# A change to a kernel

A Trainium2 kernel in raw Bass. Each change is traced through the code before it is run; then its result is given, and at the end why.

## The kernel

This version passes the check below. Parts that the changes do not touch are left out, as marked.

~~~python
from contextlib import ExitStack
import concourse.bass as bass
from concourse import mybir
ALU = mybir.AluOpType
ACT = mybir.ActivationFunctionType
F32 = mybir.dt.float32
I32 = mybir.dt.int32
U32 = mybir.dt.uint32
P = 128
Q = 4
EPS = 1e-5
GATE_EPS = 1e-8
RING = 12
DECAYS = 3
BANKS = 3
U_RING = 6
POOL_SETS = [[2, 5], [1, 3, 5, 7], [1, 3, 5, 7], [0, 2, 3, 5, 6]]
def flamingo(nc, x, ctx_t, g_xattn, g_ffn, in_w_t, conv_w, conv_b, x_w_t, dt_w_t, dt_b, a_log, d_skip,
             router_t, u_w, v_w, attr_t, attr_w, out):
    B, L, E = x.shape
    DM = ctx_t.shape[1]
    KD = DM // P
    DR = dt_w_t.shape[0]
    NS = a_log.shape[1]
    S = router_t.shape[1]
    R = u_w.shape[1] // S
    AD = attr_t.shape[0]
    TAPS = conv_w.shape[1]
    BROW = 32
    PAIRS = NS // 2
    TILES = B * Q
    BLOCKS = B * Q
    H = L // 2
    PHASE = [(b, k, 0, L) for b in range(B - 1) for k in range(Q)]
    PHASE += [(B - 1, k, c0, H) for c0 in (0, H) for k in range(Q)]
    F = len(PHASE)
    LAST = F - 1
    SPLIT = Q * (B - 1)
    EARLY = TILES - 2
    assert L == E == Q * P and S * R == Q * P and TAPS == 4 and NS == 16
    def rows_ready(T):
        return Q * (T // Q + 1) if T < EARLY else F
    def pool_pairs(b):
        return POOL_SETS[b]
    def pe_pairs(b):
        return [p for p in range(PAIRS) if p not in POOL_SETS[b]]
    def by_act(b, p):
        return b > 0 and p == pe_pairs(b)[-1]
    def on_pool(f, n):
        return n // 2 in POOL_SETS[PHASE[f][0]]
    def on_dve(f, n):
        return f == 0 and n < 2
    PE_TILES = [(f, n) for f in range(F) for n in range(NS) if not on_pool(f, n) and not on_dve(f, n)]
    POOL_TILES = [(f, p) for f in range(F) for p in pool_pairs(PHASE[f][0])]
    DIAGONALS = [(0, p) for p in pe_pairs(0)[1:] + [0]]
# ... lines 56 to 58 left out
    PE_LAST = dict(PE_TILES)
    def position(tile):
        return NS * tile[0] + tile[1]
    def first_phase(b):
        return PHASE.index((b, 0, 0, L if b + 1 < B else H))
    PAIRS_BY_DVE = [(LAST, 7)]
    PAIRS_BY_DVE += [(f, p) for f in range(SPLIT, F) for p in (1, 4)]
    PAIRS_BY_DVE += [(f, 1) for f in range(Q - 1, SPLIT)] + [(f, 5) for f in range(Q - 1, SPLIT, Q)]
    C_BY_DVE = [(f, n) for f in range(F) for n in range(NS) if (f, n // 2) in PAIRS_BY_DVE]
    C_BY_POOL = [(f, p) for f in range(F) for p in range(PAIRS) if (f, p) not in PAIRS_BY_DVE]
# ... lines 69 to 72 left out
    STATS = {}
    for T in range(EARLY):
        STATS.setdefault(rows_ready(T) + (0, 0, 1, 2)[T % Q] if rows_ready(T) < F else rows_ready(T), []).append(T)
    TURN = {}
    def pass_through(kind, i):
        TURN[kind, i] = len(TURN)
# ... lines 79 to 93 left out
    HELD = {11: [0, 1], 12: [2, 3], 13: [4, 5], 14: [6], 15: [7]}
    with ExitStack() as ctx:
        def sb(name, shape, dt=F32):
            return ctx.enter_context(nc.sbuf_tensor(name, shape, dt))
        def psum(name, shape):
            return ctx.enter_context(nc.psum_tensor(name, shape, F32))
        def sem(name):
            return ctx.enter_context(nc.semaphore(name))
        ident = sb("ident", [P, P])
        iota_i = sb("iota_i", [P, S], I32)
        iota_f = sb("iota_f", [P, S])
        eps_c = sb("eps_c", [P, Q])
        minus_half = sb("minus_half", [P, Q])
        half = sb("half", [P, Q])
        table = sb("table", [P, 1])
        a_neg = sb("a_neg", [P, Q, NS])
        cw = sb("cw", [P, Q, TAPS])
        cb = sb("cb", [P, Q])
        dsk = sb("dsk", [P, Q])
        w_small = sb("w_small", [P, Q, BROW + 2 * NS])
        w_in = sb("w_in", [P, KD, E])
# ... lines 115 to 119 left out
        aw = sb("aw", [P, S])
# ... lines 121 to 165 left out
        bc_rows = nc.dram_tensor("bc_rows", [B * 2 * NS, L], F32).ap()
# ... lines 167 to 174 left out
        s_conv = sem("conv_weights_loaded")
# ... lines 176 to 184 left out
        po_k = sem("pool_constants")
        ve_k = sem("dve_constants")
        ac_k = sem("act_constants")
# ... lines 188 to 193 left out
        pe_skip = sem("pe_d_u_turned")
        pe_y = sem("pe_y_added")
        pe_sc = sem("pe_scores")
        pe_hu = sem("pe_hu")
        pe_v = sem("pe_v")
        ac_cv = sem("act_conv_started")
        ac_th = sem("act_tanh_v")
        ac_xd = sem("act_small_copied")
        ac_sp = sem("act_softplus")
        ac_turn = sem("act_turn_copied")
        ac_da = sem("act_decay")
        ac_diag = sem("act_diagonals")
        ac_z = sem("act_z")
# ... lines 207 to 211 left out
        ve_tap = sem("dve_taps")
        ve_u = sem("dve_u")
# ... lines 214 to 234 left out
        def conv_bank(q):
            return bank_open[q] if q < 5 else p_pr
        def conv_v(q):
            return x2[:, q // Q, q % Q, :] if q < 5 else vsp[:, :]
        def close_place(T, which):
            return c_bc[:, Q * which + T % Q, :]
        def h_of(T):
            return h[:, :] if T < EARLY else close_place(T, 0)
        def ht_of(T):
            return h_t[:, :, :] if T < EARLY else close_place(T, 1).rearrange("p (k m) -> p k m", m=P)
        def hug_of(T):
            return hug[:, :] if T < EARLY else close_place(T, 2)
        def hugt_of(T):
            return hug_t[:, :, :] if T < EARLY else close_place(T, 3).rearrange("p (k m) -> p k m", m=P)
        def ot_of(T):
            return ot[:, :] if T < EARLY else state[:, T % Q, :]
        p_y_rows = p_y[:, :, :].rearrange("p t m -> p (t m)")
# ... lines 252 to 255 left out
        def v_bank(T):
            return v_close.get(T, p_v)
        def hu_bank(T):
            return hu_close.get(T, p_f)
        def last_bank(cols):
            return p_v if cols.start == 0 else p_pr
        def sc_bank(T):
            return sc_close.get(T, p_f)
        def turn_bank(kind, i):
            if kind in ("h", "hug") and i in turn_close:
                return turn_close[i][:, :].rearrange("p (t m) -> p t m", m=P)
            return p_tr
        def x2_of(T):
            return x2[:, T // Q % 2, T % Q, :]
        def slot(g):
            return state[:, g % RING, :]
        def diagonals_of(p):
            return pair_b[:, p, :].rearrange("p (n t m) -> p n t m", n=2, m=P)
        def rows_of_b(p):
            return pair_b[:, p, :].rearrange("p (n l) -> p n l", n=2)
        def broadcasts_of_b(b, p):
            return sum(p in pool_pairs(a) for a in range(b + 1)) + (p == 0)
        ZOPS = 6
        FOPS = 3
        GOPS = 9
        def wait_for_bank(eng, g):
            if g >= BANKS:
                tile = ((g - BANKS) // NS, (g - BANKS) % NS)
                if tile in kept_by_dve:
                    eng.wait_ge(ve_kept, kept_by_dve[tile] + 1)
                if tile in c_by_dve:
                    eng.wait_ge(ve_cs, c_by_dve[tile] + 1)
                else:
                    eng.wait_ge(ve_scan, g - BANKS + 1)
        def wait_for_du(eng, f):
            if f:
                eng.wait_ge(po_du, f)
            else:
                eng.wait_ge(ve_du, 1)
        block = ctx.enter_context(nc.Block())
        @block.sync
        def _(eng):
            def load_ctx(b):
                eng.dma_start(cx[:, :, :], ctx_t[b].rearrange("(k p) l -> p k l", p=P)).then_inc(s_cx, 16)
            def load_x(b, k):
                eng.dma_start(xs[:, b % 2, k, :], x[b, k * P:(k + 1) * P, :]).then_inc(s_x[b % 2][k], 16)
            def store_bc(b):
                eng.wait_ge(ac_xd, b + 1)
                eng.dma_start(bc_rows[b * 2 * NS:(b + 1) * 2 * NS, :], xd[BROW:BROW + 2 * NS, :]).then_inc(s_cst, 16)
                eng.wait_ge(s_cst, 16 * (b + 1))
            def broadcast(b, row, dest):
                rows = bc_rows[b * 2 * NS + row:b * 2 * NS + row + 2, :].rearrange("a l -> (a l)")
                return eng.dma_start(dest.rearrange("p a l -> p (a l)"), rows.partition_broadcast(P))
            def broadcast_b(b, p):
                if b:
                    before = first_phase(b) - 1
                    if p in pool_pairs(b - 1):
                        eng.wait_ge(po_dbu, by_pool[before, p] + 1)
                    else:
                        eng.wait_ge(pe_dbu, by_pe[before, 2 * p + 1] + 1)
                broadcast(b, 2 * p, rows_of_b(p)).then_inc(s_bbc[p], 16)
            def broadcast_c(b, p):
                if b:
                    before = first_phase(b) - 1
                    if (before, p) in c_by_pool:
                        eng.wait_ge(po_cs, c_by_pool[before, p] + 1)
                    else:
                        eng.wait_ge(ve_cs, c_by_dve[before, 2 * p + 1] + 1)
                broadcast(b, NS + 2 * p, c_bc[:, 2 * p:2 * p + 2, :]).then_inc(s_cbc[p], 16)
            def store_out(T):
                eng.wait_ge(ac_out, T + 1)
                if T < TILES - 1:
                    eng.dma_start(out_rows[T * P:(T + 1) * P, :], ot_of(T)).then_inc(s_out, 16)
                else:
                    eng.dma_start(out_rows[T * P:(T + 1) * P, 0:H], ot_of(T)[:, 0:H]).then_inc(s_out, 16)
                    eng.wait_ge(ac_out, T + 2)
                    eng.dma_start(out_rows[T * P:(T + 1) * P, H:E], ot_of(T)[:, H:E]).then_inc(s_out, 16)
# ... lines 333 to 335 left out
            eng.dma_start(w_in[:, :, P:], by_rows[:, :, P:]).then_inc(s_rest, 16)
            eng.dma_start(cw[:, :, :], conv_w.rearrange("(c p) k -> p c k", p=P)).then_inc(s_conv, 16)
            with nc.allow_non_contiguous_dma(reason="one number for each channel"):
                eng.dma_start(cb[:, :], conv_b.rearrange("(c p) -> p c", p=P)).then_inc(s_conv, 16)
                eng.dma_start(dsk[:, :], d_skip.rearrange("(c p) -> p c", p=P)).then_inc(s_second, 16)
            by_channel = x_w_t.rearrange("(c p) k -> p c k", p=P)
# ... lines 342 to 350 left out
                eng.dma_start(gx[:, :], g_xattn.partition_broadcast(P)).then_inc(s_w, 16)
                eng.dma_start(gf[:, :], g_ffn.partition_broadcast(P)).then_inc(s_w, 16)
            for k in range(Q):
                load_x(0, k)
            eng.wait_ge(pe_in, Q)
            load_ctx(1)
            for k in range(Q):
                load_x(1, k)
            eng.dma_start(u_sb[:, :, :], u_w.rearrange("(c p) n -> p c n", p=P)).then_inc(s_uv, 16)
            store_bc(0)
            broadcast_b(0, 0)
            broadcast_c(0, 0)
            broadcast_b(0, 2)
            broadcast_c(0, 1)
            broadcast_c(0, 2)
            broadcast_b(0, 5)
            for p in range(3, PAIRS):
                broadcast_c(0, p)
            eng.dma_start(v_sb[:, :, :], v_w.rearrange("(c p) n -> p c n", p=P)).then_inc(s_uv, 16)
            for f in range(F):
                b, k, c0, w = PHASE[f]
                turning = k == Q - 1 and b + 1 < B
                if k == 3 and b + 2 < B:
                    eng.wait_ge(pe_in, Q * (b + 2))
# ... lines 375 to 399 left out
        def _(eng):
            eng.memset(w_small[:, :, DR:BROW], 0.0).then_inc(po_k, 1)
            eng.memset(ident[:, :], 0.0).then_inc(po_k, 1)
            eng.memset(one_row[:, :], 0.0).then_inc(po_k, 1)
            eng.memset(eps_c[:, :], EPS).then_inc(po_k, 1)
            eng.memset(minus_half[:, :], -0.5).then_inc(po_k, 1)
            eng.memset(half[:, :], 0.5).then_inc(po_k, 1)
            eng.iota(iota_i[:, :], [[1, S]], base=0, channel_multiplier=0).then_inc(po_k, 1)
            eng.wait_ge(po_k, 7)
            eng.affine_select(out=ident[:, :], in_=ident[:, :], compare_op=ALU.not_equal, fill=1.0, base=0,
                              pattern=[[-1, P]], channel_multiplier=1).then_inc(po_k, 1)
            eng.affine_select(out=one_row[:, :], in_=one_row[:, :], compare_op=ALU.not_equal, fill=1.0, base=-DR,
                              pattern=[[0, 1]], channel_multiplier=1).then_inc(po_k, 1)
            def diagonals(b, i):
                p = pe_pairs(b)[i]
# ... lines 415 to 431 left out
            def times_u(f):
                b, k, c0, w = PHASE[f]
                eng.wait_ge(ve_dl, f + 1)
                eng.wait_ge(pe_turn, TURN["du", f - 1] + 1)
                eng.wait_ge(po_dbu, by_pool[f, pool_pairs(b)[0]])
                if f == 1:
                    eng.wait_ge(ve_dbu, 2)
                eng.tensor_tensor(du[:, 0:w], delta[:, f % 2, 0:w], u[:, (Q * b + k) % U_RING, c0:c0 + w],
                                  ALU.mult).then_inc(po_du, 1)
# ... lines 441 to 482 left out
            def scale_of_f(T):
                i = T % Q
                eng.wait_ge(ve_fs, FOPS * T + 3)
                if T >= Q:
                    eng.wait_ge(ac_h, T - Q + 1)
                eng.tensor_tensor(fr[:, i, 0:1], fmv[:, i, 1:2], minus_half[:, 0:1], ALU.pow).then_inc(po_fs, 1)
                eng.wait_ge(po_fs, 2 * T + 1)
                eng.tensor_scalar(fr[:, i, 1:2], fmv[:, i, 0:1], fr[:, i, 0:1], -1.0, ALU.mult, ALU.mult).then_inc(po_fs, 1)
# ... lines 491 to 556 left out
        def _(eng):
            def in_projection(q):
                b, e = q // Q, q % Q
                eng.wait_ge(s_cx, 16 * (b + 1))
                if q == 1:
                    eng.wait_ge(s_rest, 16)
                if q >= 5:
                    eng.wait_ge(ve_dl, q - 3)
                for k in range(KD):
                    mm = eng.matmul(conv_bank(q)[:, :], w_in[:, k, e * P:(e + 1) * P], cx[:, k, :],
                                    start=(k == 0), stop=(k == KD - 1))
                mm.then_inc(pe_in, 1)
            def small_projection(b, blocks):
                for k in blocks:
                    eng.wait_ge(ve_u, Q * b + Q if b else k + 1)
                    mm = eng.matmul(p_pr[0:BROW + 2 * NS, :], w_small[:, k, :], u[:, (Q * b + k) % U_RING, :],
                                    start=(k == 0), stop=(k == Q - 1))
                if Q - 1 in blocks:
                    mm.then_inc(pe_xd, 1)
            def dt_projection(f):
                b, e, c0, w = PHASE[f]
                eng.wait_ge(ac_xd, b + 1)
                if f:
                    eng.wait_ge(ve_dl, f)
                if f > 1:
                    eng.wait_ge(ve_u, min(f + Q, BLOCKS))
                eng.matmul(p_pr[:, 0:w], w_dt[:, e * P:(e + 1) * P], xd[0:DR + 1, c0:c0 + w],
                           start=True, stop=True).then_inc(pe_dt, 1)
            def bank_free(kind, i):
                if kind in ("h", "hug") and i in turn_close:
                    if kind == "hug":
                        eng.wait_ge(ac_turn, TURN["h", i] + 1)
                    else:
                        eng.wait_ge(ve_scan, NS * F)
                elif kind == "hug" and i == EARLY:
                    eng.wait_ge(ac_turn, TURN["h", i] + 1)
                elif TURN[kind, i]:
                    eng.wait_ge(ac_turn, TURN[kind, i])
            def turn_b(b):
                eng.wait_ge(ac_xd, b + 1)
                bank_free("b", b)
                for t in range(Q):
                    mm = eng.transpose(p_tr[:, t, 0:NS], xd[BROW:BROW + NS, t * P:(t + 1) * P],
                                       ident[BROW:BROW + NS, BROW:BROW + NS])
                mm.then_inc(pe_turn, 1)
            def turn(kind, i, source, blocks=Q):
                bank_free(kind, i)
                for k in range(blocks):
                    mm = eng.transpose(turn_bank(kind, i)[:, k, :], source[:, k * P:(k + 1) * P], ident[:, :])
                mm.then_inc(pe_turn, 1)
            def turn_du(f):
                wait_for_du(eng, f)
                turn("du", f, du[:, :], PHASE[f][3] // P)
            def turn_sz(f):
                eng.wait_ge(ve_sz, f + 1)
                turn("sz", f, zh[:, :], PHASE[f][3] // P)
            def turn_h(T):
                eng.wait_ge(ac_h, T + 1)
                turn("h", T, h_of(T))
            def turn_gated(T):
                eng.wait_ge(ve_hug, T + 1)
                turn("hug", T, hug_of(T))
# ... lines 619 to 634 left out
                mm.then_inc(pe_dbu, 1)
            def skip(f):
                eng.wait_ge(ac_skip, f + 1)
                if f:
                    eng.wait_ge(ve_x2, 2 * f)
                else:
                    eng.wait_ge(ac_k, 4)
                for t in range(PHASE[f][3] // P):
                    mm = eng.matmul(p_y[:, t, :], skipped[:, t * P:(t + 1) * P], ident[:, :], is_transpose=True,
                                    start=(t == 0), stop=False)
                mm.then_inc(pe_skip, 1)
            def add_y(f, n):
                if (f, n) in c_by_dve:
                    eng.wait_ge(ve_cs, c_by_dve[f, n] + 1)
                else:
                    eng.wait_ge(po_cs, c_by_pool[f, n // 2] + 1)
                blocks = PHASE[f][3] // P
                for t in range(blocks):
                    mm = eng.matmul(p_y[:, t, :], slot(NS * f + n)[:, t * P:(t + 1) * P], ident[:, :], is_transpose=True,
                                    start=False, stop=(n == NS - 1 and t == blocks - 1))
                mm.then_inc(pe_y, 1)
            def scores(T):
                eng.wait_ge(ac_turn, TURN["h", T] + 1)
                if T and T < EARLY:
                    eng.wait_ge(ve_hug, T)
                if T == EARLY:
                    eng.wait_ge(ve_scan, NS * F)
                if T > EARLY:
                    eng.wait_ge(ve_x2, 2 * F)
                for k in range(Q):
                    mm = eng.matmul(sc_bank(T)[:, 0:S], ht_of(T)[:, k, :], router[:, k, :], start=(k == 0), stop=(k == Q - 1))
                mm.then_inc(pe_sc, 1)
            def times_u_weights(T, blocks):
                if 0 in blocks:
                    if T < EARLY:
                        eng.wait_ge(ve_g, GOPS * (T + 1))
                    else:
                        eng.wait_ge(ve_hug, EARLY)
                        eng.wait_ge(ac_turn, TURN["h", T] + 1)
                for k in blocks:
                    mm = eng.matmul(hu_bank(T)[:, :], ht_of(T)[:, k, :], u_sb[:, k, :], start=(k == 0), stop=(k == Q - 1))
                if Q - 1 in blocks:
                    mm.then_inc(pe_hu, 1)
            def times_v(T, blocks):
                if 0 in blocks:
                    eng.wait_ge(ac_pre, T + 1)
                    eng.wait_ge(ac_turn, TURN["hug", T] + 1)
                for k in blocks:
                    mm = eng.matmul(v_bank(T)[:, :], hugt_of(T)[:, k, :], v_sb[:, k, :], start=False, stop=(k == Q - 1),
                                    skip_group_check=True)
                if Q - 1 in blocks:
                    mm.then_inc(pe_v, 1)
            def times_v_last(T, cols):
                eng.wait_ge(ac_pre, T + 1 if cols.start == 0 else T + 2)
                eng.wait_ge(ac_turn, TURN["hug", T] + 1)
                for k in range(Q):
                    mm = eng.matmul(last_bank(cols)[:, cols], hugt_of(T)[:, k, :], v_sb[:, k, cols], start=False,
                                    stop=(k == Q - 1), skip_group_check=True)
                mm.then_inc(pe_v, 1)
# ... lines 694 to 782 left out
        def _(eng):
            def conv_first(q):
                eng.wait_ge(pe_in, q + 1)
                if q >= 5:
                    eng.wait_ge(ve_dl, q - 3)
                eng.activation(conv_v(q), conv_bank(q)[:, :], ACT.Identity, bias=cb[:, q % Q:q % Q + 1],
                               scale=cw[:, q % Q, TAPS - 1:TAPS]).then_inc(ac_cv, 1)
            def tanh_v(q):
                eng.wait_ge(ve_tap, 3 * q + 3)
                eng.activation(conv_bank(q)[:, :], conv_v(q), ACT.Tanh).then_inc(ac_th, 1)
            def copy_small(b):
                eng.wait_ge(pe_xd, b + 1)
                if b:
                    eng.wait_ge(pe_dt, Q * b)
                    eng.wait_ge(s_cst, 16 * b)
                    eng.wait_ge(pe_turn, TURN["b", b - 1] + 1)
                eng.activation(xd[:, :], p_pr[0:BROW + 2 * NS, :], ACT.Identity, bias=one_row[:, :]).then_inc(ac_xd, 1)
            def softplus(f, part):
                w = PHASE[f][3]
                sp = vsp[:, 0:w]
                if part == 0:
                    eng.wait_ge(pe_dt, f + 1)
                    if f:
                        eng.wait_ge(ve_dl, f)
                    if f > 1:
                        eng.wait_ge(ve_u, min(f + Q, BLOCKS))
                    eng.activation(sp, p_pr[:, 0:w], ACT.Abs).then_inc(ac_sp, 1)
                elif part == 1:
                    eng.wait_ge(ac_sp, 3 * f + 1)
                    eng.activation(sp, sp, ACT.Exp, scale=-1.0).then_inc(ac_sp, 1)
                else:
                    eng.wait_ge(ac_sp, 3 * f + 2)
                    eng.activation(sp, sp, ACT.Ln, bias=1.0).then_inc(ac_sp, 1)
            def copy_turn(kind, i, dest):
                eng.wait_ge(pe_turn, TURN[kind, i] + 1)
                blocks = PHASE[i][3] // P if kind in ("du", "sz") else Q
                bank = turn_bank(kind, i)
                eng.activation(dest, bank[:, :, 0:NS] if kind == "b" else bank[:, 0:blocks, :], ACT.Copy).then_inc(ac_turn, 1)
            def copy_b(b):
                if b:
                    if b > 1:
                        eng.wait_ge(ac_diag, 2 * Q * (b - 1))
                    eng.wait_ge(po_diag, DIAGONALS.index((b, pe_pairs(b)[0])))
                copy_turn("b", b, b_t[:, :, :].rearrange("p n t -> p t n"))
            def copy_du(f):
                if f >= 2:
                    eng.wait_ge(pe_dbu, by_pe[f - 2, PE_LAST[f - 2]] + 1)
                copy_turn("du", f, du_t[:, f % 2, 0:PHASE[f][3] // P, :])
            def diagonals(b, part):
# ... lines 832 to 840 left out
                for t in range(part % 2 * 2, part % 2 * 2 + 2):
                    eng.activation(diagonals_of(p)[:, n % 2, t, :], ident[:, :], ACT.Copy,
                                   scale=b_t[:, n, t:t + 1]).then_inc(ac_diag, 1)
            def decay(f, n):
                b, k, c0, w = PHASE[f]
# ... lines 846 to 851 left out
                else:
# ... lines 853 to 855 left out
                    to = da[:, i % DECAYS, 0:w]
                eng.activation(to, delta[:, f % 2, 0:w], ACT.Exp, scale=a_neg[:, k, n:n + 1]).then_inc(ac_da, 1)
            def skip(f):
                b, k, c0, w = PHASE[f]
                if f:
                    eng.wait_ge(pe_skip, f)
                eng.activation(skipped[:, 0:w], u[:, (Q * b + k) % U_RING, c0:c0 + w], ACT.Copy,
                               scale=dsk[:, k:k + 1]).then_inc(ac_skip, 1)
            def z_part(f, part):
                b, k, c0, w = PHASE[f]
                source = xs[:, b % 2, k, c0:c0 + w]
                if part == 0:
                    eng.wait_ge(po_zs, ZOPS * (b + 1))
                    eng.wait_ge(s_x[b % 2][k], 16 * (b // 2 + 1))
                    if f:
                        eng.wait_ge(pe_turn, TURN["sz", f - 1] + 1)
                    eng.activation(zh[:, 0:w], source, ACT.Identity, bias=zr[:, b % 2, 3, k:k + 1],
                                   scale=zr[:, b % 2, 2, k:k + 1]).then_inc(ac_z, 1)
                else:
                    if f >= 6:
                        eng.wait_ge(ac_out, f - 5 if f < LAST else f - 6)
                    eng.activation(p_v[:, 0:w], source, ACT.Tanh, bias=zr[:, b % 2, 1, k:k + 1],
                                   scale=zr[:, b % 2, 0, k:k + 1]).then_inc(ac_z, 1)
            def copy_sz(f):
                if f:
                    eng.wait_ge(ve_x2, 2 * f)
                copy_turn("sz", f, sz_t[:, 0:PHASE[f][3] // P, :])
            def normed(T):
                eng.wait_ge(po_fs, 2 * T + 2)
                if T and T < EARLY:
                    eng.wait_ge(pe_turn, TURN["h", T - 1] + 1)
                if T == EARLY:
                    eng.wait_ge(po_cs, len(C_BY_POOL))
                    eng.wait_ge(ve_cs, len(C_BY_DVE))
                eng.activation(h_of(T), x2_of(T), ACT.Identity, bias=fr[:, T % Q, 1:2],
                               scale=fr[:, T % Q, 0:1]).then_inc(ac_h, 1)
            def place_residual(T):
                if T < EARLY:
                    eng.wait_ge(ve_sz, T + 6 if T + 7 < F else F)
                else:
                    eng.wait_ge(ve_x2, 2 * F)
                eng.activation(v_bank(T)[:, :], x2_of(T), ACT.Copy).then_inc(ac_pre, 1)
            def place_residual_last(T, cols):
                if cols.start == 0:
                    eng.wait_ge(ac_out, EARLY)
                else:
                    eng.wait_ge(ve_hug, EARLY + 1)
                eng.activation(last_bank(cols)[:, cols], x2_of(T)[:, cols], ACT.Copy).then_inc(ac_pre, 1)
            def copy_h(T):
                if T and T < EARLY:
                    eng.wait_ge(pe_hu, T)
                copy_turn("h", T, ht_of(T))
            def exp_scores(T):
                eng.wait_ge(ve_top, 3 * T + 3)
                if T >= Q:
                    eng.wait_ge(ve_g, GOPS * (T - Q + 1))
                eng.activation(sc_bank(T)[:, S:2 * S], sc_bank(T)[:, 0:S], ACT.Exp, bias=nmx[:, T % Q:T % Q + 1],
                               accum_out=z_sum[:, T % Q:T % Q + 1]).then_inc(ac_e, 1)
            def copy_gated(T):
                if T and T < EARLY:
                    eng.wait_ge(pe_v, T)
                copy_turn("hug", T, hugt_of(T))
            def copy_out(T):
                eng.wait_ge(pe_v, T + 1)
                if T and T < EARLY:
                    eng.wait_ge(s_out, 16 * T)
                if T == EARLY:
                    eng.wait_ge(pe_y, NS * F)
                eng.activation(ot_of(T), v_bank(T)[:, :], ACT.Copy).then_inc(ac_out, 1)
            def copy_out_last(T, cols):
                eng.wait_ge(pe_v, T + 1 if cols.start == 0 else T + 2)
                eng.activation(ot_of(T)[:, cols], last_bank(cols)[:, cols], ACT.Copy).then_inc(ac_out, 1)
            eng.wait_ge(po_k, 6)
            eng.activation(table[:, :], minus_half[:, 0:1], ACT.Exp)
            eng.wait_ge(ve_k, 2)
            conv_first(0)
            for q in range(1, Q):
                conv_first(q)
                tanh_v(q - 1)
            tanh_v(Q - 1)
            eng.wait_ge(s_second, 16 * 6)
            eng.activation(a_neg[:, :, :], a_neg[:, :, :], ACT.Exp).then_inc(ac_k, 1)
            eng.wait_ge(s_w, 16 * 5)
            eng.activation(gx[:, :], gx[:, :], ACT.Tanh).then_inc(ac_k, 1)
            eng.activation(gf[:, :], gf[:, :], ACT.Tanh).then_inc(ac_k, 1)
            eng.wait_ge(po_k, 9)
            copy_small(0)
            softplus(0, 0)
            softplus(0, 1)
            copy_b(0)
            softplus(0, 2)
            eng.wait_ge(ve_k, 4)
            for f in range(F):
                b, k, c0, w = PHASE[f]
                turning = k == Q - 1 and b + 1 < B
                tail = f - 6
                mid = f - 5 if f - 5 < EARLY else -1
                for n in range(NS):
                    decay(f, n)
                    if b and k == 0 and c0 == 0 and n in (2, 4, 6, 8):
                        diagonals(b, n // 2 - 1)
                    if f == 0 and n == 1:
                        copy_du(0)
                        conv_first(4)
                    if f == 0 and n == 5:
                        tanh_v(4)
                    if f == 0 and n == 4:
                        eng.wait_ge(pe_k, 1)
                        eng.activation(aw[:, :], p_y_rows[:, 0:S], ACT.Exp, scale=-1.0).then_inc(ac_k, 1)
                    if n == 0 and mid >= 0 and mid % Q == 0:
                        normed(mid)
                    if n == (1 if mid % Q else 2) and mid >= 0:
                        copy_h(mid)
                    if n == 3:
                        if f:
# ... lines 971 to 990 left out
                    if n == 12 and f + 5 < BLOCKS:
                        conv_first(f + 5)
                    if n == 13:
                        z_part(f, 0)
                    if n == 14:
                        z_part(f, 1)
                    if n == 15:
                        if f < LAST:
                            copy_du(f + 1)
                        if f + 5 < BLOCKS:
                            tanh_v(f + 5)
                        if Q <= f < EARLY + Q and f % Q:
                            normed(f - Q)
# ... lines 1004 to 1021 left out
        def _(eng):
            def tap(q, s):
                if s == 1:
                    eng.wait_ge(ac_cv, q + 1)
                else:
                    eng.wait_ge(ve_tap, 3 * q + s - 1)
                eng.scalar_tensor_tensor(out=conv_v(q)[:, s:], in0=conv_bank(q)[:, 0:L - s],
                                         scalar=cw[:, q % Q, TAPS - 1 - s:TAPS - s], in1=conv_v(q)[:, s:],
                                         op0=ALU.mult, op1=ALU.add).then_inc(ve_tap, 1)
            def silu_u(q):
                eng.wait_ge(ac_th, q + 1)
                if q >= U_RING:
                    eng.wait_ge(ac_skip, q - U_RING + 1)
                eng.scalar_tensor_tensor(out=u[:, q % U_RING, :], in0=conv_bank(q)[:, :], scalar=1.0, in1=conv_v(q),
                                         op0=ALU.add, op1=ALU.mult).then_inc(ve_u, 1)
            def combine(f):
                w = PHASE[f][3]
                eng.wait_ge(ac_sp, 3 * f + 3)
                if f >= 2:
                    eng.wait_ge(ac_da, NS * (f - 1))
                    wait_for_du(eng, f - 2)
                eng.scalar_tensor_tensor(out=delta[:, f % 2, 0:w], in0=p_pr[:, 0:w], scalar=0.0, in1=vsp[:, 0:w],
                                         op0=ALU.max, op1=ALU.add).then_inc(ve_dl, 1)
            def z_statistics(q):
                b, k = q // Q, q % Q
                eng.wait_ge(s_x[b % 2][k], 16 * (b // 2 + 1))
                if q:
                    eng.wait_ge(ve_zs, 2 * q)
                eng.bn_stats(zst[:, :], xs[:, b % 2, k, :]).then_inc(ve_zs, 1)
                eng.wait_ge(ve_zs, 2 * q + 1)
                if b:
                    eng.wait_ge(po_zs, ZOPS * b)
                eng.bn_aggr(zmv[:, k, :], zst[:, :]).then_inc(ve_zs, 1)
            def scan(f, n):
# ... lines 1056 to 1075 left out
                if c0:
# ... lines 1077 to 1080 left out
                    first = carry[:, k, n:n + 1]
                eng.tensor_tensor_scan(scanned, decayed, added, first, ALU.mult, ALU.add).then_inc(ve_scan, 1)
            def first_dbu(n):
                if n == 0:
                    eng.wait_ge(s_bbc[0], 16)
                eng.tensor_tensor(dbu[:, 1, n, :], du[:, :], rows_of_b(0)[:, n, :], ALU.mult).then_inc(ve_dbu, 1)
            def times_c(f, n):
                b, k, c0, w = PHASE[f]
                g = NS * f + n
                eng.wait_ge(ve_scan, g + 1)
                if k == 0:
                    eng.wait_ge(s_cbc[n // 2], 16 * (b + 1))
                if g >= RING:
                    eng.wait_ge(pe_y, g - RING + 1)
                scanned = p_s[g % BANKS][:, 0:w]
                if (f, n) in kept_by_dve:
                    eng.tensor_copy(carry[:, k, n:n + 1], scanned[:, w - 1:w]).then_inc(ve_kept, 1)
                eng.tensor_tensor(slot(g)[:, 0:w], scanned, c_bc[:, n, c0:c0 + w], ALU.mult).then_inc(ve_cs, 1)
            def silu_z(f):
                w = PHASE[f][3]
                eng.wait_ge(ac_z, 2 * f + 2)
                eng.scalar_tensor_tensor(out=zh[:, 0:w], in0=p_v[:, 0:w], scalar=1.0, in1=zh[:, 0:w], op0=ALU.add,
                                         op1=ALU.mult).then_inc(ve_sz, 1)
            def gate_y(f, part):
                b, k, c0, w = PHASE[f]
                cols, rows, blocks = slice(k * P, (k + 1) * P), slice(c0 // P, (c0 + w) // P), slice(0, w // P)
                if part == 0:
                    eng.wait_ge(pe_y, NS * (f + 1))
                    eng.wait_ge(ac_turn, TURN["sz", f] + 1)
                    eng.tensor_tensor(p_y[:, blocks, :], p_y[:, blocks, :], sz_t[:, blocks, :], ALU.mult).then_inc(ve_x2, 1)
                else:
                    eng.wait_ge(ve_x2, 2 * f + 1)
# ... lines 1113 to 1117 left out
                    eng.tensor_tensor(x2[:, b % 2, rows, cols], p_y[:, blocks, :], xs[:, b % 2, rows, cols],
                                      ALU.add).then_inc(ve_x2, 1)
            def f_statistics(T, part):
                i = T % Q
                if part == 0:
                    eng.wait_ge(ve_x2, 2 * rows_ready(T))
                    eng.bn_stats(fst[:, i, :], x2_of(T)).then_inc(ve_fs, 1)
                elif part == 1:
                    eng.wait_ge(ve_fs, FOPS * T + 1)
                    if T >= Q:
                        eng.wait_ge(po_fs, 2 * (T - Q) + 2)
                    eng.bn_aggr(fmv[:, i, :], fst[:, i, :]).then_inc(ve_fs, 1)
                else:
                    eng.wait_ge(ve_fs, FOPS * T + 2)
                    eng.tensor_scalar(fmv[:, i, 1:2], fmv[:, i, 1:2], EPS, None, ALU.add).then_inc(ve_fs, 1)
            def best_two(T, part):
                sc = sc_bank(T)[:, 0:S]
                i = T % Q
                if part == 0:
                    eng.wait_ge(pe_sc, T + 1)
                    eng.max(top[:, i, :], sc).then_inc(ve_top, 1)
                else:
                    eng.wait_ge(ve_top, 3 * T + 1)
                    if T >= Q:
                        eng.wait_ge(ac_e, T - Q + 1)
                    eng.tensor_scalar(nmx[:, i:i + 1], top[:, i, 0:1], -1.0, None, ALU.mult).then_inc(ve_top, 1)
                    eng.max_index(top_i[:, i, :], top[:, i, :], sc).then_inc(ve_top, 1)
            def gates(T, part):
# ... lines 1146 to 1149 left out
                if part == 0:
                    eng.wait_ge(ac_e, T + 1)
                    eng.wait_ge(ve_top, 3 * T + 3)
                    eng.scalar_tensor_tensor(out=e1, in0=iota_f[:, :], scalar=top_i[:, i, 0:1], in1=ex,
                                             op0=ALU.is_equal, op1=ALU.mult).then_inc(ve_g, 1)
                    eng.scalar_tensor_tensor(out=e2[:, i, :], in0=iota_f[:, :], scalar=top_i[:, i, 1:2], in1=ex,
                                             op0=ALU.is_equal, op1=ALU.mult).then_inc(ve_g, 1)
                elif part == 1:
                    made(2)
                    eng.scalar_tensor_tensor(out=em, in0=e1, scalar=1.0, in1=e2[:, i, :], op0=ALU.mult,
                                             op1=ALU.add, accum_out=a[:, 0:1]).then_inc(ve_g, 1)
                elif part == 2:
                    made(3)
                    eng.tensor_scalar(a[:, 1:2], z_sum[:, i:i + 1], GATE_EPS, a[:, 0:1], ALU.mult, ALU.add).then_inc(ve_g, 1)
                    eng.scalar_tensor_tensor(out=gsc[:, i, :], in0=em, scalar=1.0, in1=aw[:, :], op0=ALU.mult,
                                             op1=ALU.mult, accum_out=a[:, 3:4]).then_inc(ve_g, 1)
                    made(4)
                    eng.reciprocal(a[:, 2:3], a[:, 1:2]).then_inc(ve_g, 1)
                elif part == 3:
                    made(6)
                    eng.tensor_scalar(a[:, 4:5], a[:, 3:4], a[:, 2:3], 0.2, ALU.mult, ALU.mult).then_inc(ve_g, 1)
                elif part == 4:
                    made(7)
                    eng.tensor_scalar(a[:, 5:6], a[:, 4:5], 0.9, a[:, 2:3], ALU.add, ALU.mult).then_inc(ve_g, 1)
                else:
                    made(8)
                    eng.tensor_scalar(gw[:, i, :], em, a[:, 5:6], gf[:, :], ALU.mult, ALU.mult).then_inc(ve_g, 1)
            def gate_hu(T):
                eng.wait_ge(pe_hu, T + 1)
                eng.wait_ge(ve_g, GOPS * (T + 1))
                if T and T < EARLY:
                    eng.wait_ge(pe_turn, TURN["hug", T - 1] + 1)
                if T == 0:
                    eng.wait_ge(pe_k, 1)
                eng.tensor_tensor(hug_of(T).rearrange("p (s r) -> p s r", r=R),
                                  hu_bank(T)[:, :].rearrange("p (s r) -> p s r", r=R),
                                  gw[:, T % Q, :].unsqueeze(2).to_broadcast([P, S, R]), ALU.mult).then_inc(ve_hug, 1)
            eng.wait_ge(s_conv, 32)
            eng.tensor_scalar(cw[:, :, :], cw[:, :, :], 0.5, None, ALU.mult).then_inc(ve_k, 1)
            eng.tensor_scalar(cb[:, :], cb[:, :], 0.5, None, ALU.mult).then_inc(ve_k, 1)
            eng.wait_ge(ve_k, 2)
            def taps(q):
                for s in range(1, TAPS):
                    tap(q, s)
            taps(0)
            for q in range(1, Q):
                taps(q)
                silu_u(q - 1)
            silu_u(Q - 1)
            eng.wait_ge(s_w, 16 * 5)
            eng.tensor_copy(wa_wide, wa_sb[:, :].to_broadcast([AD, P])).then_inc(ve_k, 1)
            eng.wait_ge(po_k, 9)
            eng.tensor_copy(iota_f[:, :], iota_i[:, :])
            eng.wait_ge(ac_k, 1)
            eng.tensor_scalar(a_neg[:, :, :], a_neg[:, :, :], -1.0, None, ALU.mult).then_inc(ve_k, 1)
            for q in range(Q):
                z_statistics(q)
            combine(0)
            eng.wait_ge(ve_dl, 1)
            eng.tensor_tensor(du[:, :], delta[:, 0, :], u[:, 0, :], ALU.mult).then_inc(ve_du, 1)
            eng.wait_ge(ve_du, 1)
            first_dbu(0)
            first_dbu(1)
            for f in range(F):
                mid = f - 5 if f - 5 < EARLY else -1
                for n in range(NS):
                    scan(f, n)
                    if f == 0 and 2 <= n < 5:
                        tap(4, n - 1)
                    if f == 0 and n == 6:
                        silu_u(4)
                    if f == 0 and n == 7:
                        eng.wait_ge(ac_k, 4)
                        eng.tensor_scalar(aw[:, :], aw[:, :], 1.0, None, ALU.add).then_inc(ve_k, 1)
                        eng.wait_ge(ve_k, 5)
                        eng.reciprocal(aw[:, :], aw[:, :]).then_inc(ve_k, 1)
                        eng.wait_ge(ve_k, 6)
                    if n == (1 if f % Q else 14) and f + Q < BLOCKS:
                        z_statistics(f + Q)
                    if n == 2 and mid >= 0:
                        best_two(mid, 0)
                        best_two(mid, 1)
                    if n == 4 and mid >= 0:
# ... lines 1233 to 1266 left out
                    if n == 14:
                        for T in stats[1:]:
                            f_statistics(T, 1)
                        silu_z(f)
                        for T in stats[1:]:
                            f_statistics(T, 2)
                    if n == 15 and f + 5 < BLOCKS:
                        silu_u(f + 5)
                    if (f, n) in c_by_dve:
                        times_c(f, n)
            gate_y(LAST, 0)
            gate_y(LAST, 1)
            for part in range(3):
# ... lines 1280 to 1293 left out
def kernel(**inputs):
# ... lines 1295 to 1321 left out
    for name, a in arrays.items():
        a = _np.ascontiguousarray(a)
        maps[f"in_{name}"] = a
        args.append(nc.dram_tensor(f"in_{name}", a.shape, _mybir.dt.from_np(a.dtype), kind="ExternalInput").ap())
    args.append(nc.dram_tensor("out_0", given["x"].shape, _mybir.dt.float32, kind="ExternalOutput").ap())
# ... lines 1327 to 1330 left out
~~~

## The check

Each version is built for the chip and then run in the instruction-level simulator with its race detector on. The run must end, and the outputs must be finite and agree with the reference within bounds. A version can fail by a data race, a semaphore race, a deadlock, NaN or inf, wrong values, a read of memory that it has not written, or a refusal by the build. The simulator fills memory that was never written with NaN and refuses most reads of bytes that still belong to an earlier tile.

## Change 1, to the kernel above

~~~diff
--- before.py
+++ after.py
@@ -105,7 +105,6 @@
         eps_c = sb("eps_c", [P, Q])
         minus_half = sb("minus_half", [P, Q])
         half = sb("half", [P, Q])
-        table = sb("table", [P, 1])
         a_neg = sb("a_neg", [P, Q, NS])
         cw = sb("cw", [P, Q, TAPS])
         cb = sb("cb", [P, Q])
@@ -197,6 +196,7 @@
         pe_hu = sem("pe_hu")
         pe_v = sem("pe_v")
         ac_cv = sem("act_conv_started")
+        ac_u = sem("act_u")
         ac_th = sem("act_tanh_v")
         ac_xd = sem("act_small_copied")
         ac_sp = sem("act_softplus")
@@ -292,6 +292,11 @@
                 eng.wait_ge(po_du, f)
             else:
                 eng.wait_ge(ve_du, 1)
+        def wait_for_u(eng, count):
+            if count <= Q:
+                eng.wait_ge(ac_u, count)
+            else:
+                eng.wait_ge(ve_u, count - Q)
         block = ctx.enter_context(nc.Block())
         @block.sync
         def _(eng):
@@ -354,18 +359,18 @@
                 load_x(0, k)
             eng.wait_ge(pe_in, Q)
             load_ctx(1)
+            store_bc(0)
+            broadcast_b(0, 0)
+            broadcast_b(0, 2)
+            broadcast_c(0, 0)
+            broadcast_c(0, 1)
+            broadcast_b(0, 5)
+            broadcast_c(0, 2)
+            for p in range(3, PAIRS):
+                broadcast_c(0, p)
             for k in range(Q):
                 load_x(1, k)
             eng.dma_start(u_sb[:, :, :], u_w.rearrange("(c p) n -> p c n", p=P)).then_inc(s_uv, 16)
-            store_bc(0)
-            broadcast_b(0, 0)
-            broadcast_c(0, 0)
-            broadcast_b(0, 2)
-            broadcast_c(0, 1)
-            broadcast_c(0, 2)
-            broadcast_b(0, 5)
-            for p in range(3, PAIRS):
-                broadcast_c(0, p)
             eng.dma_start(v_sb[:, :, :], v_w.rearrange("(c p) n -> p c n", p=P)).then_inc(s_uv, 16)
             for f in range(F):
                 b, k, c0, w = PHASE[f]
@@ -568,7 +573,7 @@
                 mm.then_inc(pe_in, 1)
             def small_projection(b, blocks):
                 for k in blocks:
-                    eng.wait_ge(ve_u, Q * b + Q if b else k + 1)
+                    wait_for_u(eng, Q * b + Q if b else k + 1)
                     mm = eng.matmul(p_pr[0:BROW + 2 * NS, :], w_small[:, k, :], u[:, (Q * b + k) % U_RING, :],
                                     start=(k == 0), stop=(k == Q - 1))
                 if Q - 1 in blocks:
@@ -579,7 +584,7 @@
                 if f:
                     eng.wait_ge(ve_dl, f)
                 if f > 1:
-                    eng.wait_ge(ve_u, min(f + Q, BLOCKS))
+                    wait_for_u(eng, min(f + Q, BLOCKS))
                 eng.matmul(p_pr[:, 0:w], w_dt[:, e * P:(e + 1) * P], xd[0:DR + 1, c0:c0 + w],
                            start=True, stop=True).then_inc(pe_dt, 1)
             def bank_free(kind, i):
@@ -638,7 +643,7 @@
                 if f:
                     eng.wait_ge(ve_x2, 2 * f)
                 else:
-                    eng.wait_ge(ac_k, 4)
+                    eng.wait_ge(ve_k, 6)
                 for t in range(PHASE[f][3] // P):
                     mm = eng.matmul(p_y[:, t, :], skipped[:, t * P:(t + 1) * P], ident[:, :], is_transpose=True,
                                     start=(t == 0), stop=False)
@@ -787,6 +792,9 @@
                     eng.wait_ge(ve_dl, q - 3)
                 eng.activation(conv_v(q), conv_bank(q)[:, :], ACT.Identity, bias=cb[:, q % Q:q % Q + 1],
                                scale=cw[:, q % Q, TAPS - 1:TAPS]).then_inc(ac_cv, 1)
+            def silu_first(q):
+                eng.wait_ge(ve_tap, 3 * q + 3)
+                eng.activation(u[:, q % U_RING, :], conv_v(q), ACT.Silu).then_inc(ac_u, 1)
             def tanh_v(q):
                 eng.wait_ge(ve_tap, 3 * q + 3)
                 eng.activation(conv_bank(q)[:, :], conv_v(q), ACT.Tanh).then_inc(ac_th, 1)
@@ -805,7 +813,7 @@
                     if f:
                         eng.wait_ge(ve_dl, f)
                     if f > 1:
-                        eng.wait_ge(ve_u, min(f + Q, BLOCKS))
+                        wait_for_u(eng, min(f + Q, BLOCKS))
                     eng.activation(sp, p_pr[:, 0:w], ACT.Abs).then_inc(ac_sp, 1)
                 elif part == 1:
                     eng.wait_ge(ac_sp, 3 * f + 1)
@@ -859,6 +867,8 @@
                 b, k, c0, w = PHASE[f]
                 if f:
                     eng.wait_ge(pe_skip, f)
+                else:
+                    eng.wait_ge(ac_u, Q)
                 eng.activation(skipped[:, 0:w], u[:, (Q * b + k) % U_RING, c0:c0 + w], ACT.Copy,
                                scale=dsk[:, k:k + 1]).then_inc(ac_skip, 1)
             def z_part(f, part):
@@ -925,25 +935,29 @@
             def copy_out_last(T, cols):
                 eng.wait_ge(pe_v, T + 1 if cols.start == 0 else T + 2)
                 eng.activation(ot_of(T)[:, cols], last_bank(cols)[:, cols], ACT.Copy).then_inc(ac_out, 1)
-            eng.wait_ge(po_k, 6)
-            eng.activation(table[:, :], minus_half[:, 0:1], ACT.Exp)
-            eng.wait_ge(ve_k, 2)
+            eng.preload_act_table(ACT.Exp)
+            eng.wait_ge(s_conv, 32)
             conv_first(0)
-            for q in range(1, Q):
-                conv_first(q)
-                tanh_v(q - 1)
-            tanh_v(Q - 1)
+            conv_first(1)
             eng.wait_ge(s_second, 16 * 6)
             eng.activation(a_neg[:, :, :], a_neg[:, :, :], ACT.Exp).then_inc(ac_k, 1)
+            eng.preload_act_table(ACT.Silu)
+            conv_first(2)
+            silu_first(0)
+            conv_first(3)
+            silu_first(1)
             eng.wait_ge(s_w, 16 * 5)
             eng.activation(gx[:, :], gx[:, :], ACT.Tanh).then_inc(ac_k, 1)
             eng.activation(gf[:, :], gf[:, :], ACT.Tanh).then_inc(ac_k, 1)
+            silu_first(2)
+            silu_first(3)
             eng.wait_ge(po_k, 9)
             copy_small(0)
+            eng.preload_act_table_set("natural_log_exp_and_others")
             softplus(0, 0)
             softplus(0, 1)
+            softplus(0, 2)
             copy_b(0)
-            softplus(0, 2)
             eng.wait_ge(ve_k, 4)
             for f in range(F):
                 b, k, c0, w = PHASE[f]
@@ -957,11 +971,9 @@
                     if f == 0 and n == 1:
                         copy_du(0)
                         conv_first(4)
-                    if f == 0 and n == 5:
-                        tanh_v(4)
                     if f == 0 and n == 4:
                         eng.wait_ge(pe_k, 1)
-                        eng.activation(aw[:, :], p_y_rows[:, 0:S], ACT.Exp, scale=-1.0).then_inc(ac_k, 1)
+                        eng.activation(p_y_rows[:, S:2 * S], p_y_rows[:, 0:S], ACT.Exp, scale=-1.0).then_inc(ac_k, 1)
                     if n == 0 and mid >= 0 and mid % Q == 0:
                         normed(mid)
                     if n == (1 if mid % Q else 2) and mid >= 0:
@@ -994,6 +1006,8 @@
                         z_part(f, 0)
                     if n == 14:
                         z_part(f, 1)
+                        if f == 0:
+                            tanh_v(4)
                     if n == 15:
                         if f < LAST:
                             copy_du(f + 1)
@@ -1029,7 +1043,7 @@
                                          scalar=cw[:, q % Q, TAPS - 1 - s:TAPS - s], in1=conv_v(q)[:, s:],
                                          op0=ALU.mult, op1=ALU.add).then_inc(ve_tap, 1)
             def silu_u(q):
-                eng.wait_ge(ac_th, q + 1)
+                eng.wait_ge(ac_th, q - Q + 1)
                 if q >= U_RING:
                     eng.wait_ge(ac_skip, q - U_RING + 1)
                 eng.scalar_tensor_tensor(out=u[:, q % U_RING, :], in0=conv_bank(q)[:, :], scalar=1.0, in1=conv_v(q),
@@ -1160,6 +1174,8 @@
                                              op1=ALU.add, accum_out=a[:, 0:1]).then_inc(ve_g, 1)
                 elif part == 2:
                     made(3)
+                    if T == 0:
+                        eng.wait_ge(ve_k, 6)
                     eng.tensor_scalar(a[:, 1:2], z_sum[:, i:i + 1], GATE_EPS, a[:, 0:1], ALU.mult, ALU.add).then_inc(ve_g, 1)
                     eng.scalar_tensor_tensor(out=gsc[:, i, :], in0=em, scalar=1.0, in1=aw[:, :], op0=ALU.mult,
                                              op1=ALU.mult, accum_out=a[:, 3:4]).then_inc(ve_g, 1)
@@ -1184,18 +1200,16 @@
                 eng.tensor_tensor(hug_of(T).rearrange("p (s r) -> p s r", r=R),
                                   hu_bank(T)[:, :].rearrange("p (s r) -> p s r", r=R),
                                   gw[:, T % Q, :].unsqueeze(2).to_broadcast([P, S, R]), ALU.mult).then_inc(ve_hug, 1)
-            eng.wait_ge(s_conv, 32)
-            eng.tensor_scalar(cw[:, :, :], cw[:, :, :], 0.5, None, ALU.mult).then_inc(ve_k, 1)
-            eng.tensor_scalar(cb[:, :], cb[:, :], 0.5, None, ALU.mult).then_inc(ve_k, 1)
-            eng.wait_ge(ve_k, 2)
             def taps(q):
                 for s in range(1, TAPS):
                     tap(q, s)
-            taps(0)
-            for q in range(1, Q):
+            eng.wait_ge(s_conv, 32)
+            for q in range(Q):
                 taps(q)
-                silu_u(q - 1)
-            silu_u(Q - 1)
+            eng.wait_ge(ve_tap, 3 * Q)
+            eng.wait_ge(ac_u, Q)
+            eng.tensor_scalar(cw[:, :, :], cw[:, :, :], 0.5, None, ALU.mult).then_inc(ve_k, 1)
+            eng.tensor_scalar(cb[:, :], cb[:, :], 0.5, None, ALU.mult).then_inc(ve_k, 1)
             eng.wait_ge(s_w, 16 * 5)
             eng.tensor_copy(wa_wide, wa_sb[:, :].to_broadcast([AD, P])).then_inc(ve_k, 1)
             eng.wait_ge(po_k, 9)
@@ -1204,6 +1218,7 @@
             eng.tensor_scalar(a_neg[:, :, :], a_neg[:, :, :], -1.0, None, ALU.mult).then_inc(ve_k, 1)
             for q in range(Q):
                 z_statistics(q)
+            eng.wait_ge(ve_k, 4)
             combine(0)
             eng.wait_ge(ve_dl, 1)
             eng.tensor_tensor(du[:, :], delta[:, 0, :], u[:, 0, :], ALU.mult).then_inc(ve_du, 1)
@@ -1217,13 +1232,11 @@
                     if f == 0 and 2 <= n < 5:
                         tap(4, n - 1)
                     if f == 0 and n == 6:
-                        silu_u(4)
+                        eng.wait_ge(ac_k, 4)
+                        eng.tensor_scalar(p_y_rows[:, 2 * S:3 * S], p_y_rows[:, S:2 * S], 1.0, None, ALU.add).then_inc(ve_k, 1)
                     if f == 0 and n == 7:
-                        eng.wait_ge(ac_k, 4)
-                        eng.tensor_scalar(aw[:, :], aw[:, :], 1.0, None, ALU.add).then_inc(ve_k, 1)
                         eng.wait_ge(ve_k, 5)
-                        eng.reciprocal(aw[:, :], aw[:, :]).then_inc(ve_k, 1)
-                        eng.wait_ge(ve_k, 6)
+                        eng.reciprocal(aw[:, :], p_y_rows[:, 2 * S:3 * S]).then_inc(ve_k, 1)
                     if n == (1 if f % Q else 14) and f + Q < BLOCKS:
                         z_statistics(f + Q)
                     if n == 2 and mid >= 0:
@@ -1270,6 +1283,8 @@
                         silu_z(f)
                         for T in stats[1:]:
                             f_statistics(T, 2)
+                    if f == 0 and n == 15:
+                        silu_u(4)
                     if n == 15 and f + 5 < BLOCKS:
                         silu_u(f + 5)
                     if (f, n) in c_by_dve:
~~~

### Trace

1. Hunks in order.
   - `table` is dropped. Semaphore `ac_u` and `wait_for_u` (count ≤ 4 on `ac_u`, else `ve_u, count - 4`) are added.
   - Sync: `store_bc(0)` and the broadcasts go ahead of `load_x(1, k)` and `u_sb`.
   - PE: `small_projection` and `dt_projection` use `wait_for_u`; `skip(0)` waits `ve_k` 6 instead of `ac_k` 4.
   - ACT: `silu_first` writes `u`; `softplus` uses `wait_for_u`; `skip(0)` waits `ac_u` 4. The prologue is reordered with table preloads. The router exponential goes to `p_y_rows[:, S:2 * S]`. `tanh_v(4)` moves from n=5 to n=14.
   - DVE: `silu_u` waits `ac_th, q - Q + 1`. `gates(0, 2)` waits `ve_k` 6. Halving of `cw`, `cb` follows the first four blocks. `ve_k` 4 precedes `combine(0)`. The `aw` chain runs in `p_y`. `silu_u(4)` moves from n=6 to n=15.

2. Does ACT read anything unwritten after losing the `po_k` 6 and `ve_k` 2 waits? `conv_first(0)` reads `cw` and `cb`; `eng.wait_ge(s_conv, 32)` covers both transfers. `minus_half` was read only through the removed `table` instruction. `one_row` is first used in `copy_small(0)`, and `eng.wait_ge(po_k, 9)` still stands before it.

3. Values of the first four blocks. Formerly half of v was held and `(tanh + 1) * v/2` gave silu. Now `conv_first(0..3)` and `taps(0..3)` use unhalved weights, and `ACT.Silu` acts on full v. Blocks 4 to 15 keep the tanh form and need halved weights. Could the halving overtake a reader? The DVE waits `ve_tap` 12 and `ac_u` 4. The fourth `ac_u` is from `silu_first(3)`, behind `conv_first(3)` on the strict-FIFO ACT queue, and its taps needed `ac_cv` 4. Both readers are closed. `conv_first(4)` comes after ACT's `eng.wait_ge(ve_k, 4)`, with increments `cw`=1, `cb`=2, `wa_wide`=3, `a_neg`=4. DVE's own `tap(4, 1)` sits after the new `ve_k` 4 wait, so it does not depend on the DRAIN that the Trainium skill's VectorE page calls insufficient for a same-engine read-after-write.

4. Counts of `u`. `silu_first(0..3)` gives `ac_u` 1..4. `silu_u(4)` gives `ve_u` 1, `silu_u(5)` gives 2, and `silu_u(15)` gives 12. `small_projection(0)` waits `ac_u` 1..4; for b=1 it asks count 8, hence `ve_u` 4, block 7. `dt_projection(2)` asks 6, hence `ve_u` 2, block 5, the last reader of the `p_pr` conv bank. The top is `min(f+Q, 16)`, hence `ve_u` 12. All are reachable and name the intended block. Tanh counts: `tanh_v(4)` gives 1, and `silu_u(4)` waits 4-4+1=1; block 15 waits 12 of 12. These agree.

5. Other readers of `u[0..3]`. `du` for f=0 is made on DVE after `ac_u` 4. Pool `times_u(1..3)` waits `ve_dl, f + 1`, and those increments follow DVE's `ac_u` wait, so the order is transitive. ACT `skip(0)` has an explicit `ac_u` 4. Slots 4 and 5 of `u` are fresh; the rewrite of slot 0 by `silu_u(6)` waits `ac_skip` 1.

6. Prologue cycle? ACT waits `s_second` 96 before `conv_first(2)`, then `s_w` 80. The printed Sync lines put the gate loads before `wait_ge(pe_in, Q)`; some small loads are left out. PE `in_projection(0..3)` needs loads only. DVE `taps(2)` waits `ac_cv` 3, which follows `a_neg`'s Exp on ACT; that Exp does not need the DVE. `silu_first(0)` needs `ve_tap` 3 and `ac_cv` 1. DVE then waits `ac_u` 4, needing `ve_tap` 12. Nothing points back. Swapping `softplus(0, 2)` ahead of `copy_b(0)` removes a dependence of `combine(0)` on PE's turn.

7. Sync reorder: `store_bc(0)` still waits `ac_xd` 1, which passes through `pe_xd`, `ac_u` 4 and `ve_tap` 12, so everything the former `ve_u` 4 implied about tap reads holds. Batch-0 broadcasts go to fresh `pair_b` and `c_bc`. Readers keep `s_bbc`, `s_cbc`. Later `load_x(1, k)` is covered by `eng.wait_ge(s_x[b % 2][k], ...)` in `z_statistics(4)` and `z_part`.

8. Former conv banks. Scan banks are rewritten in phase 0, which is behind `silu_first(3)` and the taps. `silu_first` reads `x2` and writes SBUF, so it never touches a bank. DVE's `ac_u` wait orders ACT's bank reads before its own scans.

9. Router chain in `p_y`. PE raises `pe_k`; ACT reads `0:S`, writes `S:2S`, and raises `ac_k` 4. DVE waits `ac_k` 4, writes `2S:3S`, `ve_k` 5; waits 5; the reciprocal writes `aw`, `ve_k` 6. Bank access by ACT and DVE is ordered. Operands are fp32, legal in PSUM, disjoint columns. Width: 3S ≤ 512 needs S ≤ 170; `S * R == 512` leaves S=256 as a possible violation, but the value of S is not printed. `p_y` is then overwritten by PE `skip(0)`, which waits `ve_k` 6, past DVE's last read. `aw`'s reader at T=0 waits `ve_k` 6, on the mark.

10. Can `skip(0)` deadlock on `ve_k` 6? That increment follows `scan(0, 7)`. If PE issued `skip(0)` before the product for tile (0, 7), a cycle would close: scan 7 needs PE, PE needs scan 7. PE's main loop is left out. The ring needs `pe_y` 1 only when g=12, so a placement after tile 7 is compatible with the printed lines. For f ≥ 1 `skip` also waits `ve_x2, 2 * f`, whose `gate_y(f-1)` needs all 16 `add_y` of the earlier phase, which suggests a place well inside the phase. No printed line forms the cycle.

11. Block 4's bank now lives until n=15. `tanh_v(4)` waits `ve_tap` 15 from DVE n=2..4, so the taps have finished. Phase-0 writers of candidate banks: scans use three, `p_y` gets `skip`, `p_tr` gets turns, `p_v` gets `z_part(0, 1)` just before `tanh_v(4)`, and `p_f` is idle until `scores(0)` around f=5. With `p_f` there is no clash; with `p_v`, `tanh_v(4)` would race `silu_z(0)`'s read. `bank_open` is left out, so this stays unsettled. `conv_v(4)` is `x2[:, 1, 0, :]`, not written by `gate_y` until batch 1.

12. `silu_u(4)` at n=15 needs `ac_th` 1 from ACT n=14. ACT's `z_part(0, 0)` and `(0, 1)` before it need `po_zs` and loads, not `ve_u`. PE needs `ve_u` only from `dt_projection(2)`. `silu_u(5)` follows as before. No cycle.

13. New calls: `ACT.Silu` is in the Trainium skill's ScalarE function list; the preloads carry no operands. Nothing printed refuses them.

14. Weighing: no certain fault appears on the printed lines. The riskiest new access is the DVE chain in `p_y`, closed against PE by `eng.wait_ge(ve_k, 6)` in `skip`. The residual risks are the unseen bank of block 4 (a race) and the unseen place of `skip(0)` (a hang). The forecast is a pass.

Verdict before the run: it passes the check (chance of passing: 71 in 100).

### Result

The version passed the check.

## Why change 1 passed

A near version failed with a data race:

~~~text
RaceCondition: Single-core race (core 0)
WRITE(cw) without proper synchronization with prior op READ(cw) which is DVE instruction #12, but this WRITE is only synchronized with DVE instructions through #11.
Prior Instruction I-5663 : DVE TensorScalarPtr wait:S[dve_taps]>=11 out=[dt.float32@x2_set+1539:[[4096, 128], [1, 509]]] in=[dt.float32@p_v_set:[[512, 128], [1, 509]], dt.float32@cw_set+12:[[16, 128], [1, 1]], dt.float32@x2_set+1539:[[4096, 128], [1, 509]]] op0=AluOpType.mult reverse0=False op1=AluOpType.add reverse1=False apply_transpose=False is_tensor_scalar_addr=False is_scalar_tensor_tensor=True is_tensor_tensor_scan=False negate_second_output=False  update:S[dve_taps]++1
[cut]
~~~

From that version to this one:

~~~diff
--- before.py
+++ after.py
@@ -1207,4 +1207,6 @@
             for q in range(Q):
                 taps(q)
+            eng.wait_ge(ve_tap, 3 * Q)
+            eng.wait_ge(ac_u, Q)
             eng.tensor_scalar(cw[:, :, :], cw[:, :, :], 0.5, None, ALU.mult).then_inc(ve_k, 1)
             eng.tensor_scalar(cb[:, :], cb[:, :], 0.5, None, ALU.mult).then_inc(ve_k, 1)
~~~

The easiest place to break was the in-place halving of `cw` on the vector engine. It used to stand before every tap. Now blocks 0 to 3 read full weights, and the halving follows them because blocks 4 to 15 still need half weights.

The near version lacks `eng.wait_ge(ve_tap, 3 * Q)` and `eng.wait_ge(ac_u, Q)`. Its message names a WRITE(cw) synchronized only through DVE #11 against a read by #12. That read waits `dve_taps` >= 11, addresses `x2_set+1539` (3*512+3) and `cw_set+12` (3*4+0), and so is `tap(3, 3)`. Its own wait covers eleven taps; nothing covers its completion.

The rule comes from the message: issue order on the vector engine does not order one compute instruction's write after an earlier one's read. Here the count 3*4 = 12 covers all twelve taps. `ac_u` 4 also implies it, since `silu_first(3)` waits `ve_tap` 12, and it orders the vector engine's `du` read of `u`. Removing just one of the two waits was not run.

ACT's `cw` and `cb` reads are ordered too: `tap(3, 1)` needs `ac_cv` 4. `conv_first(4)` follows ACT's `ve_k` 4 wait. In the kernel before the change, `eng.wait_ge(ve_k, 2)` after the halving protected the same operands.

On a chip. No chip run of this version is shown, and a pass in the simulator leaves that open.

The trace in hindsight. Step 3 decided it: it asked whether the halving could overtake a reader and closed it with `ve_tap` 12 and `ac_u` 4, the two waits missing from the near version.

Step 2 is false in "`minus_half` was read only through the removed `table` instruction": `scale_of_f` on Pool still reads `minus_half[:, 0:1]`. The ACT conclusion stands.

Steps 10 and 11 rested on left-out lines, and step 9 on an unprinted S. The pass settles, for this simulator and these inputs, that `skip(0)` closes no cycle, that block 4's bank raises no race and that the `p_y` columns fit. The message also shows block 3 reading from `p_v`. Step 6 left some loads unseen; no hang occurred.

To carry over. When an in-place rescale of a shared operand moves from before its readers to after them, check that a semaphore wait covers the completion of the last reader, including readers on the same engine.
